# A change to a kernel

A Trainium2 kernel in raw Bass. Each change is traced through the code before it is run; then its result is given, and at the end why.

## The inputs

From the reference program:

~~~python
kernel_name = 'mk_lm_tower_d2_tok_ids512_r4_52d6c5'
~~~

The reference program's inputs, by name, type and shape:

~~~text
x: int32 [4, 1024]
mask_BS_i1_0: int32 [4, 1024]
L0_tok_tok_emb: float32 [8000, 128]
L0_tok_pos_emb: float32 [1024, 128]
L0_tok_Wq: float32 [2, 128, 128]
L0_tok_Wk: float32 [2, 128, 128]
L0_tok_Wv: float32 [2, 128, 128]
L0_tok_Wo: float32 [2, 128, 128]
L0_tok_bo: float32 [2, 128]
L0_tok_ln1_g: float32 [2, 128]
L0_tok_ln1_b: float32 [2, 128]
L0_tok_ln2_g: float32 [2, 128]
L0_tok_ln2_b: float32 [2, 128]
L0_tok_W1: float32 [2, 128, 512]
L0_tok_b1: float32 [2, 512]
L0_tok_W2: float32 [2, 512, 128]
L0_tok_b2: float32 [2, 128]
L0_attn_gamma: float32 [128]
L0_attn_beta: float32 [128]
L0_attn_w_xyz: float32 [128, 384]
L0_attn_b_xyz: float32 [384]
L0_attn_w_end: float32 [128, 128]
L0_attn_b_end: float32 [128]
L0_ffn_Wr: float32 [8, 128]
L0_ffn_W1: float32 [8, 512, 128]
L0_ffn_W2: float32 [8, 128, 512]
L1_attn_Wq: float32 [128, 128]
L1_attn_Wk: float32 [128, 64]
L1_attn_Wv: float32 [128, 64]
L1_ffn_gate_w: float32 [128, 16]
L1_ffn_gate_b: float32 [16]
L1_ffn_shared_w1: float32 [128, 192]
L1_ffn_shared_b1: float32 [192]
L1_ffn_shared_w2: float32 [96, 128]
L1_ffn_shared_b2: float32 [128]
L1_ffn_shared_act: float32 [5]
L1_ffn_expert_w1: float32 [16, 128, 192]
L1_ffn_expert_b1: float32 [16, 192]
L1_ffn_expert_w2: float32 [16, 96, 128]
L1_ffn_expert_b2: float32 [16, 128]
L1_ffn_expert_act: float32 [16, 5]
~~~

## The kernel

This version passes the check below. Parts that the changes do not touch are left out, as marked.

~~~python
from contextlib import ExitStack
import numpy as np
import concourse.bass as bass
from concourse import mybir
F32 = mybir.dt.float32
BF16 = mybir.dt.bfloat16
I32 = mybir.dt.int32
ALU = mybir.AluOpType
ACT = mybir.ActivationFunctionType
AX_X = mybir.AxisListType.X
P = 128
B, T = 4, 1024
N = B * T
CH = 512
NCH = N // CH
H, HD = 8, 16
U = B * H
VOCAB = 8000
LAYERS = 2
FF = 512
FB = FF // P
E0 = 8
E1 = 16
I1 = 96
WIN = 16
EPS = 1e-5
CREDIT = 4
SLOTS = 4
BIG = 3.0e38
OUTSIDE = -1.0e30
MASKED = -4.0e9
MASK_PARTS = (-3992977408.0, -7012352.0, -10240.0)
SCALE = 0.25
Q_PARTS = (0, 0, 1, 1, 0, 2)
K_PARTS = (0, 1, 0, 1, 2, 0)
STACK = 16 * len(Q_PARTS)
def geometry(mode):
    if mode == "window":
        qt, nt, pad = P - 2 * WIN, 12, WIN
        return dict(mode=mode, qt=qt, nt=nt, pad=pad, nq=qt * nt, nk=qt * (nt - 1) + P,
                               q_chunks=[(0, 384), (384, 384), (768, 384)],
                               k_chunks=[(0, 400), (400, 400), (800, 384)],
                               score_rows=STACK + 3, steps=3)
    return dict(mode=mode, qt=P, nt=T // P, pad=0, nq=T, nk=T,
                           q_chunks=[(0, CH), (CH, CH)], k_chunks=[(0, CH), (CH, CH)],
                           score_rows=STACK, steps=T // P)
def geometries():
    out = {}
    before = dict(calls=0, mx=0, red=0, sc=0, items=0, qk=0, chain=0)
# ... lines 50 to 65 left out
def max_steps(g):
    if g["mode"] == "window":
        return [(4 * s, 0, CH) for s in range(3)]
    out = []
    for t in range(g["nt"]):
        end = (t + 1) * P if g["mode"] == "causal" else T
        out += [(t, k0, min(CH, end - k0)) for k0 in range(0, end, CH)]
    return out
def at(n, step=1):
    return (n + CREDIT) * step
def build(nc, A):
    with ExitStack() as ctx:
        def sb(name, shape, dt=F32):
            return ctx.enter_context(nc.sbuf_tensor(name, shape, dt))
        credited = []
        def sem(name):
            return ctx.enter_context(nc.semaphore(name))
        def sems(prefix, names, dma=()):
            made = {}
            for n in list(names) + list(dma):
                made[n] = sem(f"{prefix}_{n}")
                credited.append((made[n], 16 if n in dma else 1))
            return made
        def scratch(name, shape, dt=F32):
            return nc.dram_tensor(name, shape, dt, kind="Internal").ap()
# ... lines 91 to 123 left out
        WORK = 20 * 1024 - 256
# ... lines 125 to 127 left out
            def take(shape, dt=F32, parts=P):
                n = int(np.prod(shape))
                words = n if dt in (F32, I32) else (n + 1) // 2
                v = work[0:parts, used[0]:used[0] + words]
                used[0] += words
                assert used[0] <= WORK, used[0]
                if dt != F32:
                    v = v.bitcast(dt)
                if len(shape) == 2:
                    v = v.rearrange("p (a b) -> p a b", a=shape[0])
                if len(shape) == 3:
                    v = v.rearrange("p (a b c) -> p a b c", a=shape[0], b=shape[1])
                return v
            return take
        bank = ctx.enter_context(nc.psum_tensor("bank", [P, 8, CH], F32))
# ... lines 143 to 148 left out
        s_settled = sem("settled")
        GEO = geometries()
# ... lines 151 to 153 left out
        def settled(eng):
            eng.sem_inc(s_settled, 1)
        def phase_end(eng, name, l=0):
            if name == "em":
                k = 1
            elif name in layer_phases:
                k = l * len(layer_phases) + (2 + layer_phases.index(name))
            else:
                k = 2 + LAYERS * len(layer_phases) + late_phases.index(name)
            settled(eng)
            eng.drain().then_inc(s_phase, 1)
            eng.wait_ge(s_phase, 5 * k)
            settled(eng)
        EM = sems("em", ["idx_f", "idx_T", "idx", "posed", "turned", "copied", "chain"], ["misc"])
        gathered = [sem("gathered0"), sem("gathered1")]
        take = area()
# ... lines 170 to 177 left out
        def em_sp(sp):
            sp.dma_start(em_tok, A["x"].rearrange("b (t p) -> (b t) p", p=P)).then_inc(EM["misc"], 16)
            sp.dma_start(em_pos, A["pos"].rearrange("(t p) d -> p t d", p=P)).then_inc(EM["misc"], 16)
# ... lines 181 to 193 left out
        def em_pe(pe):
            pe.wait_ge(EM["idx_f"], at(5))
            pe.transpose(bank[:, 7, 0:32], em_f, ident[0:32, 0:32]).then_inc(EM["idx_T"], 1)
            with pe.Fori(0, B) as b:
                for t in range(T // P):
                    g, n = t % 2, b * (T // P) + t
                    pe.wait_ge(EM["posed"], at(n + 1))
                    pe.wait_ge(EM["copied"], at(n + 1 - 2))
                    pe.transpose(bank[:, g, 0:P], em_sum[g], ident[:, :]).then_inc(EM["turned"], 1)
# ... lines 203 to 219 left out
        def em_act(act):
            with act.Fori(0, B) as b:
                for t in range(T // P):
                    g, n = t % 2, b * (T // P) + t
                    act.wait_ge(EM["turned"], at(n + 1))
                    act.activation(xT[:, bass.ds(n * P, P)], bank[:, g, 0:P], ACT.Copy).then_inc(EM["copied"], 1)
        LR = 4
        take = area()
# ... lines 228 to 232 left out
        LN_NAMES = ["mean", "cent", "sq", "var", "log", "rstd", "vr", "vrr", "newton", "raw", "norm", "done"]
# ... lines 234 to 246 left out
        def ln_pool(pool, S, base):
            with pool.Fori(0, NCH // LR) as i:
                for g in range(LR):
                    n = base + LR * i + g
                    t = ln_t[:, g, :]
                    pool.wait_ge(S["vr"], at(n + 1))
                    pool.tensor_tensor(t, t, ln_r[:, g, :], ALU.mult).then_inc(S["vrr"], 1)
                    pool.wait_ge(S["vrr"], at(n + 1))
                    settled(pool)
                    pool.tensor_scalar(t, t, -0.5, 1.5, ALU.mult, ALU.add).then_inc(S["newton"], 1)
        def ln_dve(v, S, base, src, gained=None):
            with v.Fori(0, NCH // LR) as i:
                for g in range(LR):
# ... lines 260 to 265 left out
                for g in range(LR):
# ... lines 267 to 269 left out
                    v.scalar_tensor_tensor(out=ln_t[:, g, :], in0=bank[:, LR + g, :], scalar=EPS,
                                           in1=ln_r[:, g, :], op0=ALU.add, op1=ALU.mult).then_inc(S["vr"], 1)
                    if gained is not None:
                        v.wait_ge(S["done"], at(gained + LR * i + g + 1 - LR))
                    v.tensor_tensor(ln_n[:, g, :], ln_c[:, g, :], ln_r[:, g, :], ALU.mult).then_inc(S["raw"], 1)
                for g in range(LR):
                    c, n = LR * i + g, base + LR * i + g
                    v.wait_ge(S["newton"], at(n + 1))
                    v.wait_ge(S["raw"], at(n + 1))
                    out = hT[:, bass.ds(c * CH, CH)] if gained is None else ln_n[:, g, :]
                    v.tensor_tensor(out, ln_n[:, g, :], ln_t[:, g, :], ALU.mult).then_inc(S["norm"], 1)
        def ln_act(act, S, base, gain):
            settled(act)
            act.preload_act_table_set("natural_log_exp_and_others")
            with act.Fori(0, NCH // LR) as i:
# ... lines 285 to 289 left out
                for g in range(LR):
# ... lines 291 to 293 left out
                    act.activation(ln_r[:, g, :], bank[:, LR + g, :], ACT.Ln,
                                   bias=eps_t[:, 0:1]).then_inc(S["log"], 1)
                for g in range(LR):
                    n = base + LR * i + g
                    act.wait_ge(S["log"], at(n + 1))
                    act.activation(ln_r[:, g, :], ln_r[:, g, :], ACT.Exp, scale=-0.5).then_inc(S["rstd"], 1)
                if gain is not None:
                    for g in range(LR):
                        act.wait_ge(S["norm"], at(base + LR * i + g + 1))
                        act.activation(hT[:, bass.ds((LR * i + g) * CH, CH)], ln_n[:, g, :], ACT.Identity,
                                       bias=gain[1], scale=gain[0]).then_inc(S["done"], 1)
        def qkv_buffers(g):
            take = area()
# ... lines 307 to 321 left out
        QB = {m: qkv_buffers(GEO[m]) for m in GEO}
        QK_NAMES = ["h", "mm", "evac", "q", "k", "chain", "m"]
        QK_DMA = ["stored", "mask", "mrows", "rope"]
        def qkv_items(g):
            items = [("q", c, w) for c, w in g["q_chunks"]] + [("k", c, w) for c, w in g["k_chunks"]]
            return items + [("v", t, 4) for t in range(0, g["nt"], 4)]
        def qkv_pool(pool, S, l, g):
            R = QB[g["mode"]]
# ... lines 330 to 343 left out
        def qkv_pe(pe, S, l, g, wq, wk, wv, wq2=None, wk2=None, bv=None):
            R = QB[g["mode"]]
# ... lines 346 to 369 left out
        def qkv_act(act, S, l, g, bq=0.0, bk=0.0):
            R = QB[g["mode"]]
# ... lines 372 to 391 left out
        def qkv_dve(v, S, l, g):
            R = QB[g["mode"]]
# ... lines 394 to 400 left out
                def link(ins):
                    ins.then_inc(S["chain"], 1)
                    count[0] += 1
                    v.wait_ge(S["chain"], at(base + count[0]))
# ... lines 405 to 433 left out
        def qkv_sp(sp, S, l, g):
            R = QB[g["mode"]]
# ... lines 436 to 440 left out
            with sp.Fori(0, B) as b:
# ... lines 442 to 447 left out
                for j, part in enumerate(Q_PARTS):
                    sp.dma_start(q_stack[bass.ds(b * H, H), j * HD:(j + 1) * HD, 0:g["nq"]],
                                 R["qp"][:, part, 0:g["nq"]]).then_inc(S["stored"], 16)
                sp.wait_ge(S["q"], at(g["before"]["qk"] + (n + 1) * (n_q + n_k)))
                for j, part in enumerate(K_PARTS):
                    sp.dma_start(k_stack[bass.ds(b * H, H), j * HD:(j + 1) * HD, 0:g["nk"]],
                                 R["kp"][:, part, 0:g["nk"]]).then_inc(S["stored"], 16)
                if g["mode"] == "window":
                    for h in range(H):
# ... lines 457 to 464 left out
        def first(g, l):
            return (g["before"]["calls"] + l) * U
# ... lines 467 to 480 left out
        AB = {m: attn_buffers(GEO[m]) for m in GEO}
        AT_NAMES = ["init", "vpad", "mx", "red", "neg", "mt", "split", "sc", "exp", "pv", "oev", "chain"]
        AT_DMA = ["load0", "load1", "load2", "load3", "row0", "row1", "row2", "row3", "z0", "z1"]
        def slot_sem(S, kind, j):
            return {"load": [S["load0"], S["load1"], S["load2"], S["load3"]], "row": [S["row0"], S["row1"], S["row2"], S["row3"]],
                    "z": [S["z0"], S["z1"]]}[kind][j]
        def scrambled(scr):
            return scr.rearrange("u d t -> u (d t)").rearrange("u (s h r) -> u s h r", s=8, h=HD)
        def attn_sp(sp, S, l, g):
            R = AB[g["mode"]]
            def load(i, j):
                u, s = 4 * i + j, slot_sem(S, "load", j)
                rows = g["score_rows"]
                sp.dma_start(R["q"][0:STACK, j, 0:g["nq"]],
                             q_stack[bass.ds(u, 1), :, 0:g["nq"]].rearrange("u r t -> (u r) t")).then_inc(s, 16)
                sp.dma_start(R["k"][0:rows, j, 0:g["nk"]],
                             k_stack[bass.ds(u, 1), 0:rows, 0:g["nk"]].rearrange("u r t -> (u r) t")).then_inc(s, 16)
                sp.dma_start(R["vc"][:, j, 0:g["nt"], :].rearrange("p t d -> p (t d)"),
                             v_flat[bass.ds(u, 1), :, 0:g["nt"] * HD].rearrange("u p x -> (u p) x")).then_inc(s, 16)
            def row(i, j):
                s = slot_sem(S, "row", j)
                sp.wait_ge(S["split"], at(first(g, l) + 4 * i + j + 1))
                for x in range(3):
                    sp.dma_start(R["q"][g["score_rows"] + x:g["score_rows"] + x + 1, j, 0:g["nq"]],
                                 R["ap"][0:g["nt"], j, x, 0:g["qt"]]).then_inc(s, 16)
            def store(i, j):
                u = 4 * i + j
                sp.wait_ge(S["oev"], at(first(g, l) + u + 1))
                for x, dst in ((0, num_scr), (32, den_scr)):
                    if g["mode"] == "causal":
                        sp.dma_start(scrambled(dst)[bass.ds(u, 1), :, :, :].rearrange("u s h r -> (u h) s r"),
                                     R["z"][x:x + HD, j % 2, 0:T].rearrange("p (s r) -> p s r", s=8)
                                     ).then_inc(slot_sem(S, "z", j % 2), 16)
                        continue
                    sp.dma_start(dst[bass.ds(u, 1), :, :].rearrange("u d t -> (u d) t"),
                                 R["z"][x:x + HD, j % 2, 0:T]).then_inc(slot_sem(S, "z", j % 2), 16)
# ... lines 517 to 534 left out
        def attn_pool(pool, S, l, g):
            R = AB[g["mode"]]
# ... lines 537 to 548 left out
        def attn_pe(pe, S, l, g):
            R = AB[g["mode"]]
            MS = max_steps(g)
            NS = len(MS) + 1
# ... lines 553 to 577 left out
            def turn_max(i, j):
                u = first(g, l) + 4 * i + j
                pe.wait_ge(S["neg"], at(u + 1))
                pe.wait_ge(S["red"], at(g["before"]["red"] + (l * U + 4 * i + j) * NS + NS - 2))
                pe.transpose(bank[0:g["nt"], (j * NS + NS - 1) % 2, 0:g["qt"]], R["m"][0:g["qt"], j, 0:g["nt"]],
                             ident[0:g["qt"], 0:g["qt"]]).then_inc(S["mt"], 1)
# ... lines 584 to 658 left out
        def attn_act(act, S, l, g):
            R = AB[g["mode"]]
# ... lines 661 to 677 left out
        def attn_dve(v, S, l, g):
            R = AB[g["mode"]]
            MS = max_steps(g)
            NS = len(MS) + 1
            def maxima(i, j):
# ... lines 683 to 695 left out
                else:
                    v.tensor_reduce(R["m"][:, j, 0:g["nt"]], R["mh"][:, j, :, :], AX_X, ALU.max).then_inc(S["neg"], 1)
                v.wait_ge(S["mt"], at(u + 1))
                mt = bank[0:g["nt"], (j * NS + NS - 1) % 2, 0:g["qt"]]
                rest = R["a"][0:g["nt"], j, 0:g["qt"]]
                part = [R["ap"][0:g["nt"], j, x, 0:g["qt"]] for x in range(3)]
                v.tensor_scalar(part[0], mt, -1.0, None, ALU.mult).then_inc(S["chain"], 1)
                v.wait_ge(S["chain"], at(3 * u + 1))
                v.scalar_tensor_tensor(out=rest, in0=mt, scalar=-1.0, in1=part[0], op0=ALU.mult,
                                       op1=ALU.subtract).then_inc(S["red"], 1)
                v.wait_ge(S["red"], at(g["before"]["red"] + (l * U + 4 * i + j) * NS + NS))
                v.tensor_copy(part[1], rest).then_inc(S["chain"], 1)
                v.wait_ge(S["chain"], at(3 * u + 2))
                v.tensor_tensor(part[2], rest, part[1], ALU.subtract).then_inc(S["chain"], 1)
                v.wait_ge(S["chain"], at(3 * u + 3))
                v.sem_inc(S["split"], 1)
# ... lines 712 to 735 left out
        take = area()
# ... lines 737 to 741 left out
        OU_NAMES = ["log", "rec", "dr", "newton", "raw", "z", "mm", "x"]
        OU_DMA = ["in0", "in1"]
        def out_sp(sp, S, l, scramble=False):
            with sp.Fori(0, B) as b:
                for g in range(2):
# ... lines 747 to 758 left out
        def out_act(act, S, l):
            settled(act)
            act.preload_act_table_set("natural_log_exp_and_others")
            with act.Fori(0, B) as b:
                for g in range(2):
                    n = l * NCH + 2 * b + g
                    act.wait_ge(S["in0"] if g == 0 else S["in1"], at(2 * (l * B + b + 1), 16))
                    act.wait_ge(S["z"], at(n + 1 - 2))
                    act.activation(ou_r[:, g, :], ou_d[:, g, :], ACT.Ln).then_inc(S["log"], 1)
                    act.wait_ge(S["log"], at(n + 1))
                    act.activation(ou_r[:, g, :], ou_r[:, g, :], ACT.Exp, scale=-1.0).then_inc(S["rec"], 1)
        def out_pool(pool, S, l):
            with pool.Fori(0, B) as b:
                for g in range(2):
                    n = l * NCH + 2 * b + g
                    pool.wait_ge(S["rec"], at(n + 1))
                    pool.wait_ge(S["z"], at(n + 1 - 2))
                    pool.tensor_tensor(ou_t[:, g, :], ou_d[:, g, :], ou_r[:, g, :], ALU.mult).then_inc(S["dr"], 1)
                    pool.wait_ge(S["dr"], at(n + 1))
                    settled(pool)
                    pool.tensor_scalar(ou_t[:, g, :], ou_t[:, g, :], -1.0, 2.0, ALU.mult, ALU.add
                                       ).then_inc(S["newton"], 1)
        def out_dve(v, S, l, bias, project=True):
            def z(n, g):
                v.wait_ge(S["rec"], at(n + 1))
                v.wait_ge(S["mm"], at(n + 1 - 2))
                v.tensor_tensor(ou_z[:, g, :], ou_n[:, g, :], ou_r[:, g, :], ALU.mult).then_inc(S["raw"], 1)
                v.wait_ge(S["raw"], at(n + 1))
                v.wait_ge(S["newton"], at(n + 1))
                v.tensor_tensor(ou_z[:, g, :], ou_z[:, g, :], ou_t[:, g, :], ALU.mult).then_inc(S["z"], 1)
            def add(n, g, c):
                x = xT[:, bass.ds(c * CH, CH)]
                if project:
                    v.wait_ge(S["mm"], at(n + 1))
                    v.scalar_tensor_tensor(out=x, in0=bank[:, g, :], scalar=bias, in1=x, op0=ALU.add,
                                           op1=ALU.add).then_inc(S["x"], 1)
                else:
                    v.wait_ge(S["z"], at(n + 1))
                    v.tensor_tensor(x, x, ou_z[:, g, :], ALU.add).then_inc(S["mm"], 1)
            with v.Fori(0, B) as b:
                n = l * NCH + 2 * b
# ... lines 800 to 803 left out
        def out_pe(pe, S, l, wo):
            with pe.Fori(0, B) as b:
                for g in range(2):
                    n = l * NCH + 2 * b + g
                    pe.wait_ge(S["z"], at(n + 1))
                    pe.wait_ge(S["x"], at(n + 1 - 2))
                    pe.matmul(bank[:, g, :], wo, ou_z[:, g, :], start=True, stop=True).then_inc(S["mm"], 1)
        take = area()
        ff_r = take([2, FB, CH])
        FF_NAMES = ["up", "act", "down", "x"]
        def ffn_pe(pe, S, l):
            def up(c, g):
                for k in range(FB):
                    pe.wait_ge(S["act"], at((l * NCH + c) * FB + k + 1 - 4))
                    pe.matmul(bank[:, k, :], w_tok1[:, k * P:(k + 1) * P], hT[:, bass.ds(c * CH, CH)],
                              start=True, stop=True).then_inc(S["up"], 1)
            def down(c, g):
                pe.wait_ge(S["x"], at(l * NCH + c + 1 - 2))
                for k in range(FB):
                    pe.wait_ge(S["act"], at((l * NCH + c) * FB + k + 1))
                    last = pe.matmul(bank[:, 4 + g, :], w_tok2[:, k, :], ff_r[:, g, k, :],
                                     start=(k == 0), stop=(k == FB - 1))
                last.then_inc(S["down"], 1)
# ... lines 827 to 835 left out
        def ffn_act(act, S, l):
            with act.Fori(0, NCH // 2) as i:
                for g in range(2):
                    c = l * NCH + 2 * i + g
                    act.wait_ge(S["down"], at(c + 1 - 2))
                    for k in range(FB):
                        act.wait_ge(S["up"], at(c * FB + k + 1))
                        act.activation(ff_r[:, g, k, :], bank[:, k, :], ACT.Relu,
                                       bias=b1_tok[:, k:k + 1]).then_inc(S["act"], 1)
        def ffn_dve(v, S, l):
            with v.Fori(0, NCH // 2) as i:
                for g in range(2):
                    v.wait_ge(S["down"], at(l * NCH + 2 * i + g + 1))
                    x = xT[:, bass.ds((2 * i + g) * CH, CH)]
                    v.scalar_tensor_tensor(out=x, in0=bank[:, 4 + g, :], scalar=vec_tok[:, 5:6], in1=x,
                                           op0=ALU.add, op1=ALU.add).then_inc(S["x"], 1)
        NT_ = N // P
        take = area()
# ... lines 854 to 857 left out
        GA_NAMES = ["mm", "lg", "turn", "tok", "chain", "shift", "exp", "gates", "rows", "copied"]
        GA_DMA = ["out"]
        def gate_views(E):
            return [x[:, 0:NT_ * E].rearrange("p (t e) -> p t e", e=E) for x in ga_buf]
        def gate_pe(pe, S, E, wr):
# ... lines 863 to 876 left out
            for x in range(NT_ * E // P):
                last = pe.transpose(bank[:, 4, x * P:(x + 1) * P], ga_buf[5][:, x * P:(x + 1) * P], ident[:, :])
            last.then_inc(S["rows"], 1)
        def gate_act(act, S, E, bias):
            with act.Fori(0, NCH // 2) as i:
                for g in range(2):
                    n = 2 * i + g
                    act.wait_ge(S["mm"], at(n + 1))
                    act.wait_ge(S["turn"], at(n + 1 - 2))
                    act.activation(ga_l[0:E, g, :], bank[0:E, g, :], ACT.Identity, bias=bias).then_inc(S["lg"], 1)
            key = gate_views(E)[1]
            act.wait_ge(S["shift"], at(1))
            act.activation(key, key, ACT.Exp).then_inc(S["exp"], 1)
        def gate_dve(v, S, E):
            lt, key, order, first, second, w = gate_views(E)
            count = [0]
            def link(ins):
                ins.then_inc(S["chain"], 1)
                count[0] += 1
                v.wait_ge(S["chain"], at(count[0]))
            def wide(x):
                return x.unsqueeze(2).broadcast_to([P, NT_, E])
            def pick(one, source, top):
                link(v.tensor_reduce(top, source, AX_X, ALU.max))
                link(v.tensor_tensor(key, source, wide(top), ALU.is_equal))
                link(v.tensor_tensor(key, key, order, ALU.mult))
                link(v.tensor_reduce(ga_m[2], key, AX_X, ALU.max))
                link(v.tensor_tensor(one, order, wide(ga_m[2]), ALU.is_equal))
# ... lines 905 to 924 left out
            link(v.reciprocal(ga_m[3], ga_m[2]))
            v.tensor_tensor(w, key, wide(ga_m[3]), ALU.mult).then_inc(S["gates"], 1)
            v.wait_ge(S["rows"], at(1))
            n = NT_ * E // P
            v.tensor_copy(ga_out[:, 0:n, :], bank[:, 4, 0:n * P].rearrange("p (a b) -> p a b", a=n)
                          ).then_inc(S["copied"], 1)
        def gate_sp(sp, S, E, scr):
            sp.wait_ge(S["copied"], at(1))
            sp.dma_start(scr.rearrange("t e p -> (t e) p").rearrange("(x r) p -> r x p", r=P),
                         ga_out[:, 0:NT_ * E // P, :]).then_inc(S["out"], 16)
            sp.wait_ge(S["out"], at(1, 16))
        take = area()
# ... lines 937 to 939 left out
        MO_NAMES = ["up", "act", "down", "t", "x"]
        MO_DMA = ["g0", "g1", "g2", "g3"]
        def moe_sp(sp, S):
            with sp.Fori(0, NCH) as c:
                for e in range(E0):
                    sp.wait_ge(S["t"], at(c * E0 + e + 1 - 4))
                    sp.dma_start(mo_g[:, e % 4, :].rearrange("p (t q) -> p t q", t=4),
                                 g0_scr[bass.ds(c * 4, 4), e, :].partition_broadcast(P)
                                 ).then_inc([S["g0"], S["g1"], S["g2"], S["g3"]][e % 4], 16)
        def moe_pe(pe, S):
            def up(c, e):
                for k in range(FB):
                    pe.wait_ge(S["act"], at((c * E0 + e) * FB + k + 1 - 4))
                    pe.matmul(bank[:, k, :], w_e1[:, e, k * P:(k + 1) * P], hT[:, bass.ds(c * CH, CH)],
                              start=True, stop=True).then_inc(S["up"], 1)
            def down(c, e):
                n = c * E0 + e
                pe.wait_ge(S["t"], at(n + 1 - 2))
                for k in range(FB):
                    pe.wait_ge(S["act"], at(n * FB + k + 1))
                    last = pe.matmul(bank[:, 4 + e % 2, :], w_e2[:, e, k, :], mo_r[:, e % 2, k, :],
                                     start=(k == 0), stop=(k == FB - 1))
                last.then_inc(S["down"], 1)
# ... lines 963 to 974 left out
        def moe_act(act, S):
            settled(act)
            act.preload_act_table(ACT.Gelu)
            with act.Fori(0, NCH) as c:
                for e in range(E0):
                    n = c * E0 + e
                    act.wait_ge(S["down"], at(n + 1 - 2))
                    for k in range(FB):
                        act.wait_ge(S["up"], at(n * FB + k + 1))
                        act.activation(mo_r[:, e % 2, k, :], bank[:, k, :], ACT.Gelu).then_inc(S["act"], 1)
        def moe_dve(v, S):
            with v.Fori(0, NCH) as c:
                for e in range(E0):
                    n = c * E0 + e
                    v.wait_ge(S["down"], at(n + 1))
                    v.wait_ge([S["g0"], S["g1"], S["g2"], S["g3"]][e % 4], at(c * 2 + e // 4 + 1, 16))
                    v.wait_ge(S["x"], at(n + 1 - 2))
                    v.tensor_tensor(mo_t[:, e % 2, :], bank[:, 4 + e % 2, :], mo_g[:, e % 4, :],
                                    ALU.mult).then_inc(S["t"], 1)
                    v.wait_ge(S["t"], at(n + 1))
                    x = xT[:, bass.ds(c * CH, CH)]
                    v.tensor_tensor(x, x, mo_t[:, e % 2, :], ALU.add).then_inc(S["x"], 1)
        E2 = E1 + 1
        ROWS = E2 * I1
        KB = -(-ROWS // P)
        GB = E1 * I1 // P
        take = area()
        sw_wg = take([ROWS])
        sw_wu = take([ROWS])
        sw_w2 = take([KB, P])
        sw_p = take([7, KB])
        sw_c = take([2, KB])
        sw_n = take([2, KB])
        sw_eb = take([P])
        sw_cw = take([CH])
        sw_g = take([4, CH])
        sw_gt = take([3, CH])
        sw_gg = take([4, CH])
        sw_sg = take([3, CH])
        sw_ut = take([3, CH])
        sw_u = take([4, CH])
        sw_t = take([2, CH])
        sw_o = take([3, CH])
        SW_NAMES = ["prep", "ones", "hg", "hu", "gt", "ut", "gg", "clip", "u", "sg", "t", "o", "down", "x"]
        SW_DMA = ["w", "g0", "g1", "g2", "g3", "cw"]
        def rows(k):
            return min(P, ROWS - k * P)
        def over(c, k, r):
            if k >= r:
                return at(c * KB + k + 1 - r)
            last = max(x for x in range(KB) if x % r == k)
            return at(c * KB + last + 1 - KB)
        def segments(k):
            out, r = [], k * P
            while r < (k + 1) * P:
                end = min((k + 1) * P, (r // I1 + 1) * I1)
                out.append((r - k * P, end - r, r // I1))
                r = end
            return out
        def swi_sp(sp, S):
            for dst, src in ((sw_wg, A["sw1g"]), (sw_wu, A["sw1u"]), (sw_w2, A["sw2"]), (sw_p, A["sact"]),
                             (sw_eb[0:E2], A["sb2"])):
                sp.dma_start(dst, src).then_inc(S["w"], 16)
            sp.wait_ge(S["ones"], at(1))
            with sp.Fori(0, NCH) as c:
                sp.wait_ge(S["down"], at(c * KB))
                sp.dma_start(sw_cw[0:E1, :].rearrange("e (t q) -> e t q", t=4),
                             g1_scr[bass.ds(c * 4, 4), :, :].rearrange("t e q -> e t q")).then_inc(S["cw"], 16)
                for k in range(GB):
                    sp.wait_ge(S["u"], at(c * KB + k + 1 - 4 if k >= 4 else c * KB + GB - 4 + k + 1 - KB))
                    for r, n, e in segments(k):
                        sp.dma_start(sw_g[r:r + n, k % 4, :].rearrange("p (t q) -> p t q", t=4),
                                     g1_scr[bass.ds(c * 4, 4), e, :].partition_broadcast(n)
                                     ).then_inc([S["g0"], S["g1"], S["g2"], S["g3"]][k % 4], 16)
        def swi_pool(pool, S):
            pool.memset(sw_cw[0:E2, :], 1.0).then_inc(S["ones"], 1)
            pool.wait_ge(S["prep"], at(5))
            with pool.Fori(0, NCH) as c:
                for k in range(KB):
                    n, m = c * KB + k, rows(k)
                    pool.wait_ge(S["gt"], at(n + 1))
                    pool.wait_ge(S["t"], over(c, k, 4))
                    settled(pool)
                    pool.tensor_scalar(sw_gg[0:m, k % 4, :], sw_gt[0:m, k % 3, :], sw_n[0:m, 0, k:k + 1],
                                       None, ALU.max).then_inc(S["gg"], 1)
                    pool.wait_ge(S["ut"], at(n + 1))
                    pool.wait_ge(S["o"], over(c, k, 4))
                    settled(pool)
                    pool.tensor_scalar(sw_u[0:m, k % 4, :], sw_ut[0:m, k % 3, :], sw_n[0:m, 1, k:k + 1],
                                       sw_p[0:m, 4, k:k + 1], ALU.max, ALU.add).then_inc(S["clip"], 1)
                    pool.wait_ge(S["clip"], at(n + 1))
                    if k < GB:
                        pool.wait_ge([S["g0"], S["g1"], S["g2"], S["g3"]][k % 4],
                                     at(2 * (c * (GB // 4) + k // 4 + 1), 16))
                        pool.tensor_tensor(sw_u[0:m, k % 4, :], sw_u[0:m, k % 4, :], sw_g[0:m, k % 4, :],
                                           ALU.mult).then_inc(S["u"], 1)
                    else:
                        pool.sem_inc(S["u"], 1)
        def swi_pe(pe, S):
            def hidden(c, k):
                m = rows(k)
                for x, (w, done, read) in enumerate(((sw_wg, S["hg"], S["gt"]), (sw_wu, S["hu"], S["ut"]))):
                    pe.wait_ge(read, over(c, k, 3))
                    pe.matmul(bank[0:m, 3 * x + k % 3, :], w[:, k * P:k * P + m],
                              hT[:, bass.ds(c * CH, CH)], start=True, stop=True).then_inc(done, 1)
            def down(c, k):
                if k == 0:
                    pe.wait_ge(S["x"], at(c))
                    pe.wait_ge(S["cw"], at(c + 1, 16))
                    pe.matmul(bank[:, 6, :], sw_eb[0:E2, :], sw_cw[0:E2, :], start=True, stop=False)
                pe.wait_ge(S["o"], at(c * KB + k + 1))
                pe.matmul(bank[:, 6, :], sw_w2[0:rows(k), k, :], sw_o[0:rows(k), k % 3, :],
                          start=False, stop=(k == KB - 1)).then_inc(S["down"], 1)
            def chunk(c, more):
                for k in range(KB):
                    if k + 3 < KB:
                        hidden(c, k + 3)
                    elif more:
                        hidden(c + 1, k + 3 - KB)
                    down(c, k)
            pe.wait_ge(S["w"], at(5, 16))
            for k in range(3):
                hidden(0, k)
            with pe.Fori(0, NCH - 1) as c:
                chunk(c, True)
            chunk(NCH - 1, False)
        def swi_act(act, S):
            act.wait_ge(S["prep"], at(1))
            act.activation(sw_c, sw_c, ACT.Exp, scale=-1.0).then_inc(S["prep"], 1)
            act.wait_ge(S["prep"], at(2))
            act.activation(sw_c, sw_c, ACT.Ln, bias=one_t[:, 0:1]).then_inc(S["prep"], 1)
            settled(act)
            act.preload_act_table(ACT.Sigmoid)
            with act.Fori(0, NCH) as c:
                for k in range(KB):
                    m = rows(k)
                    act.wait_ge(S["gg"], at(c * KB + k + 1))
                    act.wait_ge(S["t"], over(c, k, 3))
                    act.activation(sw_sg[0:m, k % 3, :], sw_gg[0:m, k % 4, :], ACT.Sigmoid,
                                   scale=sw_p[0:m, 2, k:k + 1]).then_inc(S["sg"], 1)
        def swi_dve(v, S):
            raw = sw_p[:, 5:7, :]
            v.wait_ge(S["w"], at(5, 16))
            v.scalar_tensor_tensor(out=sw_c, in0=raw, scalar=-1.0, in1=raw, op0=ALU.mult,
                                   op1=ALU.max).then_inc(S["prep"], 1)
            v.wait_ge(S["prep"], at(3))
            v.scalar_tensor_tensor(out=sw_c, in0=raw, scalar=0.0, in1=sw_c, op0=ALU.max,
                                   op1=ALU.add).then_inc(S["prep"], 1)
            v.wait_ge(S["prep"], at(4))
            v.tensor_scalar(sw_n, sw_c, -1.0, None, ALU.mult).then_inc(S["prep"], 1)
            def clip_above(c, k):
                n, m = c * KB + k, rows(k)
                for x, (ready, done, read, dst) in enumerate(((S["hg"], S["gt"], S["gg"], sw_gt),
                                                              (S["hu"], S["ut"], S["clip"], sw_ut))):
                    v.wait_ge(ready, at(n + 1))
                    v.wait_ge(read, over(c, k, 3))
                    v.tensor_scalar(dst[0:m, k % 3, :], bank[0:m, 3 * x + k % 3, :], sw_p[0:m, x, k:k + 1],
                                    sw_c[0:m, x, k:k + 1], ALU.add, ALU.min).then_inc(done, 1)
            def product(c, k):
                n, m = c * KB + k, rows(k)
                v.wait_ge(S["sg"], at(n + 1))
                v.scalar_tensor_tensor(out=sw_t[0:m, k % 2, :], in0=sw_sg[0:m, k % 3, :],
                                       scalar=sw_p[0:m, 3, k:k + 1], in1=sw_gg[0:m, k % 4, :],
                                       op0=ALU.mult, op1=ALU.mult).then_inc(S["t"], 1)
                v.wait_ge(S["t"], at(n + 1))
                v.wait_ge(S["u"], at(n + 1))
                v.wait_ge(S["down"], over(c, k, 3))
                v.tensor_tensor(sw_o[0:m, k % 3, :], sw_t[0:m, k % 2, :], sw_u[0:m, k % 4, :],
                                ALU.mult).then_inc(S["o"], 1)
            def chunk(c, more):
                for k in range(KB):
                    if k + 2 < KB:
                        clip_above(c, k + 2)
                    elif more:
                        clip_above(c + 1, k + 2 - KB)
                    product(c, k)
                v.wait_ge(S["down"], at((c + 1) * KB))
                x = xT[:, bass.ds(c * CH, CH)]
                v.tensor_tensor(x, x, bank[:, 6, :], ALU.add).then_inc(S["x"], 1)
            clip_above(0, 0)
            clip_above(0, 1)
            with v.Fori(0, NCH - 1) as c:
                chunk(c, True)
            chunk(NCH - 1, False)
        take = area()
        fi_s = take([2, CH])
        fi_o = take([2, CH])
        FI = sems("fi", ["staged", "turned", "copied"], ["out0", "out1"])
        def fin_dve(v):
            with v.Fori(0, NCH // 2) as i:
                for g in range(2):
                    v.wait_ge(FI["turned"], at(2 * i + g + 1 - 2))
                    v.tensor_copy(fi_s[:, g, :], xT[:, bass.ds((2 * i + g) * CH, CH)]).then_inc(FI["staged"], 1)
        def fin_pe(pe):
            with pe.Fori(0, NCH // 2) as i:
                for g in range(2):
                    pe.wait_ge(FI["staged"], at(2 * i + g + 1))
                    pe.wait_ge(FI["copied"], at(2 * i + g + 1 - 2))
                    for t in range(4):
                        last = pe.transpose(bank[:, g, t * P:(t + 1) * P], fi_s[:, g, t * P:(t + 1) * P], ident[:, :])
                    last.then_inc(FI["turned"], 1)
        def fin_act(act):
            with act.Fori(0, NCH // 2) as i:
                for g in range(2):
                    act.wait_ge(FI["turned"], at(2 * i + g + 1))
                    act.wait_ge(FI["out0"] if g == 0 else FI["out1"], at(i, 16))
                    act.activation(fi_o[:, g, :], bank[:, g, :], ACT.Copy).then_inc(FI["copied"], 1)
        def fin_sp(sp):
            with sp.Fori(0, NCH // 2) as i:
                for g in range(2):
                    sp.wait_ge(FI["copied"], at(2 * i + g + 1))
                    sp.dma_start(A["out"][bass.ds((2 * i + g) * CH, CH), :].rearrange("(t q) d -> q t d", q=P),
                                 fi_o[:, g, :].rearrange("p (t d) -> p t d", t=4)
                                 ).then_inc(FI["out0"] if g == 0 else FI["out1"], 16)
            sp.wait_ge(FI["out0"], at(NCH // 2, 16))
            sp.wait_ge(FI["out1"], at(NCH // 2, 16))
        win, full, causal = (GEO[m] for m in ("window", "full", "causal"))
        LN = sems("ln", LN_NAMES)
        QKV = sems("qkv", QK_NAMES, QK_DMA)
        AT = sems("attn", AT_NAMES, AT_DMA)
        OT, O0, O1 = (sems(x, OU_NAMES, OU_DMA) for x in ("out_tok", "out_a0", "out_a1"))
        FT = sems("ffn_tok", FF_NAMES)
        G0, G1 = (sems(x, GA_NAMES, GA_DMA) for x in ("gate0", "gate1"))
        MO = sems("moe", MO_NAMES, MO_DMA)
        SW = sems("swi", SW_NAMES, SW_DMA)
        RE = sems("res", ["x"])
        v_flat = v_scr.rearrange("b h p x -> (b h) p x")
        N_W = 11
        ln_at = lambda k: NCH * k
        def vt(i):
            return vec_tok[:, i:i + 1]
        def va(i):
            return vec_a0[:, i:i + 1]
        def started(eng):
            eng.wait_ge(s_credit, 1)
            eng.wait_ge(s_const, 2)
        block = ctx.enter_context(nc.Block())
        @block.sync
        def _(sp):
            started(sp)
            em_sp(sp)
            for dst, src in ((w_a0, A["a0_w"]), (vec_a0, A["a0_v"]), (bv_a0, A["a0_bv"]), (w_a1, A["a1_w"]),
                             (wr0, A["wr0"]), (wr1, A["wr1"]), (br1, A["br1"]), (w_e1, A["e1"]), (w_e2, A["e2"])):
                sp.dma_start(dst[:], src).then_inc(s_w, 16)
            phase_end(sp, "em")
            with sp.Fori(0, LAYERS) as l:
                for dst, src in ((w_tok, A["tok_w"]), (w_tok1, A["tok_w1"]), (w_tok2, A["tok_w2"]),
                                 (vec_tok, A["tok_v"]), (b1_tok, A["tok_b1"])):
                    shape = "o p a b -> (o p) a b" if len(dst.shape) == 3 else "o p a -> (o p) a"
                    s = src[bass.ds(l, 1)]
                    sp.dma_start(dst[:], s.rearrange(shape)).then_inc(s_wl, 16)
                phase_end(sp, "ln1", l)
                qkv_sp(sp, QKV, l, win)
# ... lines 1228 to 1262 left out
        def _(pool):
# ... lines 1264 to 1276 left out
            pool.wait_ge(s_const, 1)
            def keep(m, pattern, base, mult):
                return pool.affine_select(out=m, in_=m, compare_op=ALU.is_ge, fill=OUTSIDE, base=base,
                                          pattern=pattern, channel_multiplier=mult)
            qt = P - 2 * WIN
            order = [0]
            def link(ins):
                ins.then_inc(s_pool, 1)
                order[0] += 1
                pool.wait_ge(s_pool, order[0])
# ... lines 1287 to 1393 left out
        def _(v):
# ... lines 1395 to 1413 left out
            with v.Fori(0, NCH) as c:
                x = xT[:, bass.ds(c * CH, CH)]
                v.tensor_tensor(x, x, hT[:, bass.ds(c * CH, CH)], ALU.add).then_inc(RE["x"], 1)
            v.wait_ge(RE["x"], at(NCH))
            phase_end(v, "res")
# ... lines 1419 to 1499 left out
def rope_tables():
    t = np.arange(T, dtype=np.float64)
    out = []
    for d in (P, P // 2):
        i = np.arange(d // 2, dtype=np.float64)
        theta = 10000.0 ** (-(2.0 * (i - 1.0))) / d
        ang = t[:, None] * theta[None, :]
        cos, sin = np.cos(ang).astype(np.float32), np.sin(ang).astype(np.float32)
        c = np.repeat(cos, 2, axis=1).T
        s = np.stack([sin, -sin], axis=-1).reshape(T, d).T
        out.append((c, s))
    return out
def kernel(**inputs):
# ... lines 1513 to 1516 left out
    def pack(*arrays):
        return np.ascontiguousarray(np.stack(arrays, axis=-1))
    def blocks(rows):
        short = -len(rows) % P
        rows = np.concatenate([rows, np.zeros((short, rows.shape[1]), rows.dtype)])
        return rows.reshape(-1, P, rows.shape[1]).transpose(1, 0, 2)
    def columns(w, order):
        return w[:, order]
# ... lines 1525 to 1560 left out
    for name, v in arrays.items():
        v = np.ascontiguousarray(v)
        sent[f"in_{name}"] = v
        aps[name] = nc.dram_tensor(f"in_{name}", v.shape, _mybir.dt.from_np(v.dtype), kind="ExternalInput").ap()
    aps["out"] = nc.dram_tensor("out", (N, P), _mybir.dt.float32, kind="ExternalOutput").ap()
# ... lines 1566 to 1569 left out
~~~

## The check

Each version is built for the chip and then run in the instruction-level simulator with its race detector on. The run must end, and the outputs must be finite and agree with the reference within bounds. A version can fail by a data race, a semaphore race, a deadlock, NaN or inf, wrong values, a read of memory that it has not written, or a refusal by the build. The simulator fills memory that was never written with NaN and refuses most reads of bytes that still belong to an earlier tile. The race detector takes semaphore waits and drains, with what follows from them, as order. Queue order serves between TensorE's matmuls and transposes, except in the row-tile case below; on another engine it does not order a compute instruction's write after an earlier compute instruction's read, whatever the distance. It also counts as data races, when nothing orders them, two engines on one PSUM bank and 32-partition quadrant, reads included; two matmuls from different row tiles of one tiling mode into one bank and quadrant; and two Pool instructions in which different Q7 cores both read or both write the same 16 partitions, the cores being counted from each operand's start partition. A wait on an engine's compute instruction covers its earlier compute instructions. Most reads of SBUF or PSUM bytes last written under another tensor's name are refused, padding included.

## Change 1, to the kernel above

~~~diff
--- before.py
+++ after.py
@@ -1009,10 +1009,10 @@
         sw_cw = take([CH])
         sw_g = take([4, CH])
         sw_gt = take([3, CH])
-        sw_gg = take([4, CH])
+        sw_gg = take([5, CH])
         sw_sg = take([3, CH])
         sw_ut = take([3, CH])
-        sw_u = take([4, CH])
+        sw_u = take([5, CH])
         sw_t = take([2, CH])
         sw_o = take([3, CH])
         SW_NAMES = ["prep", "ones", "hg", "hu", "gt", "ut", "gg", "clip", "u", "sg", "t", "o", "down", "x"]
@@ -1023,6 +1023,15 @@
             if k >= r:
                 return at(c * KB + k + 1 - r)
             last = max(x for x in range(KB) if x % r == k)
+            return at(c * KB + last + 1 - KB)
+        def slot(k, r):
+            return k % r if k < GB else r
+        def over_slot(c, k, r):
+            if k >= GB:
+                return at(c * KB)
+            if k >= r:
+                return at(c * KB + k + 1 - r)
+            last = max(x for x in range(GB) if x % r == k)
             return at(c * KB + last + 1 - KB)
         def segments(k):
             out, r = [], k * P
@@ -1041,35 +1050,20 @@
                 sp.dma_start(sw_cw[0:E1, :].rearrange("e (t q) -> e t q", t=4),
                              g1_scr[bass.ds(c * 4, 4), :, :].rearrange("t e q -> e t q")).then_inc(S["cw"], 16)
                 for k in range(GB):
-                    sp.wait_ge(S["u"], at(c * KB + k + 1 - 4 if k >= 4 else c * KB + GB - 4 + k + 1 - KB))
+                    sp.wait_ge(S["u"], at(c * GB + k + 1 - 4))
                     for r, n, e in segments(k):
                         sp.dma_start(sw_g[r:r + n, k % 4, :].rearrange("p (t q) -> p t q", t=4),
                                      g1_scr[bass.ds(c * 4, 4), e, :].partition_broadcast(n)
                                      ).then_inc([S["g0"], S["g1"], S["g2"], S["g3"]][k % 4], 16)
         def swi_pool(pool, S):
             pool.memset(sw_cw[0:E2, :], 1.0).then_inc(S["ones"], 1)
-            pool.wait_ge(S["prep"], at(5))
             with pool.Fori(0, NCH) as c:
-                for k in range(KB):
-                    n, m = c * KB + k, rows(k)
-                    pool.wait_ge(S["gt"], at(n + 1))
-                    pool.wait_ge(S["t"], over(c, k, 4))
-                    settled(pool)
-                    pool.tensor_scalar(sw_gg[0:m, k % 4, :], sw_gt[0:m, k % 3, :], sw_n[0:m, 0, k:k + 1],
-                                       None, ALU.max).then_inc(S["gg"], 1)
-                    pool.wait_ge(S["ut"], at(n + 1))
-                    pool.wait_ge(S["o"], over(c, k, 4))
-                    settled(pool)
-                    pool.tensor_scalar(sw_u[0:m, k % 4, :], sw_ut[0:m, k % 3, :], sw_n[0:m, 1, k:k + 1],
-                                       sw_p[0:m, 4, k:k + 1], ALU.max, ALU.add).then_inc(S["clip"], 1)
-                    pool.wait_ge(S["clip"], at(n + 1))
-                    if k < GB:
-                        pool.wait_ge([S["g0"], S["g1"], S["g2"], S["g3"]][k % 4],
-                                     at(2 * (c * (GB // 4) + k // 4 + 1), 16))
-                        pool.tensor_tensor(sw_u[0:m, k % 4, :], sw_u[0:m, k % 4, :], sw_g[0:m, k % 4, :],
-                                           ALU.mult).then_inc(S["u"], 1)
-                    else:
-                        pool.sem_inc(S["u"], 1)
+                for k in range(GB):
+                    pool.wait_ge(S["clip"], at(c * KB + k + 1))
+                    pool.wait_ge([S["g0"], S["g1"], S["g2"], S["g3"]][k % 4],
+                                 at(2 * (c * (GB // 4) + k // 4 + 1), 16))
+                    pool.tensor_tensor(sw_u[:, k % 4, :], sw_u[:, k % 4, :], sw_g[:, k % 4, :],
+                                       ALU.mult).then_inc(S["u"], 1)
         def swi_pe(pe, S):
             def hidden(c, k):
                 m = rows(k)
@@ -1103,15 +1097,32 @@
             act.activation(sw_c, sw_c, ACT.Exp, scale=-1.0).then_inc(S["prep"], 1)
             act.wait_ge(S["prep"], at(2))
             act.activation(sw_c, sw_c, ACT.Ln, bias=one_t[:, 0:1]).then_inc(S["prep"], 1)
-            settled(act)
             act.preload_act_table(ACT.Sigmoid)
-            with act.Fori(0, NCH) as c:
+            def move(c, k):
+                for x, (ready, done, read, dst) in enumerate(((S["hg"], S["gt"], S["gg"], sw_gt),
+                                                              (S["hu"], S["ut"], S["clip"], sw_ut))):
+                    m = rows(k)
+                    act.wait_ge(ready, at(c * KB + k + 1))
+                    act.wait_ge(read, over(c, k, 3))
+                    act.activation(dst[0:m, k % 3, :], bank[0:m, 3 * x + k % 3, :], ACT.Identity,
+                                   bias=sw_p[0:m, x, k:k + 1]).then_inc(done, 1)
+            def chunk(c, more):
                 for k in range(KB):
+                    if k + 2 < KB:
+                        move(c, k + 2)
+                    elif more:
+                        move(c + 1, k + 2 - KB)
                     m = rows(k)
                     act.wait_ge(S["gg"], at(c * KB + k + 1))
-                    act.wait_ge(S["t"], over(c, k, 3))
-                    act.activation(sw_sg[0:m, k % 3, :], sw_gg[0:m, k % 4, :], ACT.Sigmoid,
+                    act.wait_ge(S["t"], over_slot(c, k, 2))
+                    act.activation(sw_sg[0:m, slot(k, 2), :], sw_gg[0:m, slot(k, 4), :], ACT.Sigmoid,
                                    scale=sw_p[0:m, 2, k:k + 1]).then_inc(S["sg"], 1)
+            act.wait_ge(S["prep"], at(8))
+            move(0, 0)
+            move(0, 1)
+            with act.Fori(0, NCH - 1) as c:
+                chunk(c, True)
+            chunk(NCH - 1, False)
         def swi_dve(v, S):
             raw = sw_p[:, 5:7, :]
             v.wait_ge(S["w"], at(5, 16))
@@ -1122,37 +1133,44 @@
                                    op1=ALU.add).then_inc(S["prep"], 1)
             v.wait_ge(S["prep"], at(4))
             v.tensor_scalar(sw_n, sw_c, -1.0, None, ALU.mult).then_inc(S["prep"], 1)
-            def clip_above(c, k):
+            for x, part in enumerate((sw_n[:, 1, :], sw_c[:, 1, :], sw_p[:, 1, :])):
+                v.wait_ge(S["prep"], at(5 + x))
+                v.tensor_tensor(part, part, sw_p[:, 4, :], ALU.add).then_inc(S["prep"], 1)
+            v.wait_ge(S["prep"], at(8))
+            def clip(c, k):
                 n, m = c * KB + k, rows(k)
-                for x, (ready, done, read, dst) in enumerate(((S["hg"], S["gt"], S["gg"], sw_gt),
-                                                              (S["hu"], S["ut"], S["clip"], sw_ut))):
-                    v.wait_ge(ready, at(n + 1))
-                    v.wait_ge(read, over(c, k, 3))
-                    v.tensor_scalar(dst[0:m, k % 3, :], bank[0:m, 3 * x + k % 3, :], sw_p[0:m, x, k:k + 1],
-                                    sw_c[0:m, x, k:k + 1], ALU.add, ALU.min).then_inc(done, 1)
+                v.wait_ge(S["gt"], at(n + 1))
+                v.wait_ge(S["t"], over_slot(c, k, 4))
+                v.tensor_scalar(sw_gg[0:m, slot(k, 4), :], sw_gt[0:m, k % 3, :], sw_c[0:m, 0, k:k + 1],
+                                sw_n[0:m, 0, k:k + 1], ALU.min, ALU.max).then_inc(S["gg"], 1)
+                v.wait_ge(S["ut"], at(n + 1))
+                v.wait_ge(S["o"], over_slot(c, k, 4))
+                v.tensor_scalar(sw_u[0:m, slot(k, 4), :], sw_ut[0:m, k % 3, :], sw_c[0:m, 1, k:k + 1],
+                                sw_n[0:m, 1, k:k + 1], ALU.min, ALU.max).then_inc(S["clip"], 1)
             def product(c, k):
                 n, m = c * KB + k, rows(k)
                 v.wait_ge(S["sg"], at(n + 1))
-                v.scalar_tensor_tensor(out=sw_t[0:m, k % 2, :], in0=sw_sg[0:m, k % 3, :],
-                                       scalar=sw_p[0:m, 3, k:k + 1], in1=sw_gg[0:m, k % 4, :],
+                v.scalar_tensor_tensor(out=sw_t[0:m, k % 2, :], in0=sw_sg[0:m, slot(k, 2), :],
+                                       scalar=sw_p[0:m, 3, k:k + 1], in1=sw_gg[0:m, slot(k, 4), :],
                                        op0=ALU.mult, op1=ALU.mult).then_inc(S["t"], 1)
                 v.wait_ge(S["t"], at(n + 1))
-                v.wait_ge(S["u"], at(n + 1))
+                if k < GB:
+                    v.wait_ge(S["u"], at(c * GB + k + 1))
                 v.wait_ge(S["down"], over(c, k, 3))
-                v.tensor_tensor(sw_o[0:m, k % 3, :], sw_t[0:m, k % 2, :], sw_u[0:m, k % 4, :],
+                v.tensor_tensor(sw_o[0:m, k % 3, :], sw_t[0:m, k % 2, :], sw_u[0:m, slot(k, 4), :],
                                 ALU.mult).then_inc(S["o"], 1)
             def chunk(c, more):
                 for k in range(KB):
                     if k + 2 < KB:
-                        clip_above(c, k + 2)
+                        clip(c, k + 2)
                     elif more:
-                        clip_above(c + 1, k + 2 - KB)
+                        clip(c + 1, k + 2 - KB)
                     product(c, k)
                 v.wait_ge(S["down"], at((c + 1) * KB))
                 x = xT[:, bass.ds(c * CH, CH)]
                 v.tensor_tensor(x, x, bank[:, 6, :], ALU.add).then_inc(S["x"], 1)
-            clip_above(0, 0)
-            clip_above(0, 1)
+            clip(0, 0)
+            clip(0, 1)
             with v.Fori(0, NCH - 1) as c:
                 chunk(c, True)
             chunk(NCH - 1, False)
~~~

### Trace

**Step 1, the hunks in order.**
(a) `sw_gg` and `sw_u` grow from 4 to 5 slots.
(b) New helpers `slot` and `over_slot` map k=12 to a private slot.
(c) SP's wait on `u` now counts GB per chunk.
(d) Pool loses `wait_ge(S["prep"], at(5))`, both `tensor_scalar` clips with their waits on `gt`, `t`, `ut`, `o`, its `settled` calls and the `sem_inc` of `u`. It keeps the multiply by `sw_g`.
(e) ACT loses one `settled`. It gains `move`, which reads banks 0-5 into `sw_gt`/`sw_ut`, and a skewed loop.
(f) DVE adds three `prep` operations on `sw_n`, `sw_c`, `sw_p`. `clip` replaces `clip_above`, and `product` changes slots and waits.

**Step 2, constants and space.** ROWS = 17*96 = 1632, KB = 13, GB = 12, rows(12) = 96. Words: 1632+1632+1664 = 4928; +91+26+26+128+512 = 5711; `sw_g` 2048 gives 7759; `sw_gt` 1536 gives 9295; `sw_gg` 2560 gives 11855; `sw_sg` and `sw_ut` give 14927; `sw_u` 2560 gives 17487; `sw_t` 1024 gives 18511; `sw_o` 1536 gives 20047. In bytes that is 80188 against 80896 for WORK = 20224 words. It fits by 708 bytes if the unprinted `area` starts at 0.

**Step 3, are the `over_slot` thresholds right?** With r=4, k=0..3 take last = 8..11. For (c,0) the count is 13c-4, so previous-chunk item 8 (ordinal 13(c-1)+9) is done. That was slot 0's last user, because k=12 now sits in slot 4. A middle case, k=7, gives 13c+4: item 3 done. k=12 gives 13c: the previous item 12 done. With r=2, k=0 takes last 10 and k=1 takes 11; k=12 uses `sw_sg` slot 2 of 3. The smallest value is `over_slot(0,0,4)`: -4+4 = 0, a wait that is already met. No threshold is negative.

**Step 4, SP and `sw_g`.** `at(c * GB + k + 1 - 4)`: since 12%4 = 0, the slot's previous user is always four Pool multiplies back, across chunks too. At c=0,k=0 the value is 1, met by the credit of 4. At c=1,k=0 it is at(9), which is multiply 8 of chunk 0, slot 0. Every 128-row block crosses one multiple of 96 (block 0 splits 96+32, block 1 64+64, block 2 32+96), so two DMAs per item match `at(2 * (c * 3 + k//4 + 1), 16)`. Only the multiply now raises `u`, past the credit of 4, so the new numbering is consistent with `c * GB + k + 1` in `product`.

**Step 5, Pool's removed waits.** The multiply reads `sw_u` after `S["clip"]` at c*KB+k+1, which DVE's second `tensor_scalar` raises. It no longer touches `sw_n`, `sw_p`, `sw_gt` or `sw_gg`, so `prep`, `gt` and `ut` are not needed there. Full 128 partitions are right for k<12. Operands are fp32 in SBUF with matching partitions on each core.

**Step 6, constants and values.** `prep`: DVE 1, ACT 2, ACT 3, DVE 4, DVE 5, then waits at 5, 6, 7 raise 6, 7, 8. `sw_n` is -c before row 1 of each gains `sw_p` row 4. The old result was max(min(up+p1, c1), -c1)+p4. The new one is max(min(up+p1+p4, c1+p4), -c1+p4), equal up to rounding. The gate row is untouched. Adding to `sw_c` after the `sw_n` instruction has read it is covered by the wait at 5. ACT reads biases only after `at(8)`, and so does DVE's `clip`.

**Step 7, ACT `move`.** ACT may read PSUM, and it writes fp32 SBUF with a [m,1] bias. It waits `hg`/`hu` for the matmul, and PE's `wait_ge(read, over(c, k, 3))` on `gt`/`ut` protects the bank until ACT has read it. k=12 and the next k=0 share bank 0 and `sw_gt` slot 0: over(c+1,0,3) = 13(c+1), so item 12 must be moved and clipped first. DVE now reads only bank 6, after `down`; PE rewrites it after `x`. No bank is met by two engines without a wait. Identity under the Sigmoid table: the Trainium skill's ScalarE page says cheap functions such as identity are in every set.

**Step 8, the dropped `settled(act)`.** It was a bare `sem_inc` with no wait, so it never waited for the Ln activation to finish. No printed line waits on `s_settled`. The preload now directly follows an activation, with no wait between. Whether the builder wants something there is not shown; nothing printed says so.

**Step 9, does product(c,12) lose its order on `sw_u`?** Formerly `u` covered DVE's read through Pool. Now k=12 has no `u` wait, and no DVE line waits on `clip`. However `v.wait_ge(S["t"], at(n + 1))` waits for the `scalar_tensor_tensor` of item 12, issued after clip(c,12) on the same DVE queue. A wait on a compute instruction covers its engine's earlier compute instructions, so the write is ordered. `sw_gg` slot 4 is ordered through gg, ACT, sg.

**Step 10, slot reuse.** `clip` rewrites `sw_gg` after `t` of the old item; that product waited on `sg`, so the sigmoid read is finished as well. `sw_u` is rewritten after `o`, whose instruction followed `u`, so Pool's write is ordered. `sw_sg` is rewritten after `t`. `sw_t` slots: the wait on `t` of item k-1 covers the read of item k-2. From k=12 to the next k=0, both slot 0, `wait_ge(S["down"], at((c + 1) * KB))` implies PE saw `o` of item 12.

**Step 11, can it deadlock?** Start: PE hidden 0,1,2; ACT move 0,1; DVE clip 0,1; ACT move 2, sigmoid 0; DVE clip 2, product 0. Middle k: move(k+2) needs clip(k-1), which DVE issues in trip k-3; sigmoid(k) needs product(k-2) and clip(k). clip(k+2) needs move(k+2), whose hidden(k+2) is in PE trip k-1 after down(k-2). Boundary: PE trip 10 hidden(c+1,0) needs move(c,12) of ACT trip 10, whose hidden(c,12) came in PE trip 9. move(c+1,0) in ACT trip 11 needs clip(c,12) of DVE trip 10, which precedes product 10. clip(c+1,0) in trip 11 needs items up to 8, finished. DVE's closing wait needs down 12; before it, hidden(c+1,2) needs only move 11. SP waits for down 13c before feeding chunk c, and only product(c,·) needs it. In the last chunk no next-chunk calls are made on ACT, DVE or PE. No cycle appears.

**Step 12, weighing.** The riskiest new access is product(c,12) reading `sw_u` slot 4 without `u`; the wait on `t` at n+1 closes it. Remaining doubt lies in the unprinted `area` start and the preload without `settled`. The forecast is that the version passes.

Verdict before the run: it passes the check (chance of passing: 88 in 100).

### Result

The version passed the check.

## Why change 1 passed

A near version failed with a semaphore race:

~~~text
SemaphoreRace: DVE (I-11025) waits for semaphore $240 swi_u >= 14, which can be met by Pool (I-2707) (incremented it to 14) and also by Pool (I-2718) (incremented it to 17): on hardware the wait may pass after either.
~~~

From that version to this one (the hunks that bear on the fault; 3 others are left out):

~~~diff
--- before.py
+++ after.py
@@ -1042,5 +1051,5 @@
                              g1_scr[bass.ds(c * 4, 4), :, :].rearrange("t e q -> e t q")).then_inc(S["cw"], 16)
                 for k in range(GB):
-                    sp.wait_ge(S["u"], at(c * KB + k + 1 - 4 if k >= 4 else c * KB + GB - 4 + k + 1 - KB))
+                    sp.wait_ge(S["u"], at(c * GB + k + 1 - 4))
                     for r, n, e in segments(k):
                         sp.dma_start(sw_g[r:r + n, k % 4, :].rearrange("p (t q) -> p t q", t=4),
@@ -1056,5 +1065,4 @@
                     pool.tensor_tensor(sw_u[:, k % 4, :], sw_u[:, k % 4, :], sw_g[:, k % 4, :],
                                        ALU.mult).then_inc(S["u"], 1)
-                pool.sem_inc(S["u"], 1)
         def swi_pe(pe, S):
             def hidden(c, k):
@@ -1133,21 +1141,22 @@
                 n, m = c * KB + k, rows(k)
                 v.wait_ge(S["gt"], at(n + 1))
-                v.wait_ge(S["t"], over(c, k, 4))
-                v.tensor_scalar(sw_gg[0:m, k % 4, :], sw_gt[0:m, k % 3, :], sw_c[0:m, 0, k:k + 1],
+                v.wait_ge(S["t"], over_slot(c, k, 4))
+                v.tensor_scalar(sw_gg[0:m, slot(k, 4), :], sw_gt[0:m, k % 3, :], sw_c[0:m, 0, k:k + 1],
                                 sw_n[0:m, 0, k:k + 1], ALU.min, ALU.max).then_inc(S["gg"], 1)
                 v.wait_ge(S["ut"], at(n + 1))
-                v.wait_ge(S["o"], over(c, k, 4))
-                v.tensor_scalar(sw_u[0:m, k % 4, :], sw_ut[0:m, k % 3, :], sw_c[0:m, 1, k:k + 1],
+                v.wait_ge(S["o"], over_slot(c, k, 4))
+                v.tensor_scalar(sw_u[0:m, slot(k, 4), :], sw_ut[0:m, k % 3, :], sw_c[0:m, 1, k:k + 1],
                                 sw_n[0:m, 1, k:k + 1], ALU.min, ALU.max).then_inc(S["clip"], 1)
             def product(c, k):
                 n, m = c * KB + k, rows(k)
                 v.wait_ge(S["sg"], at(n + 1))
-                v.scalar_tensor_tensor(out=sw_t[0:m, k % 2, :], in0=sw_sg[0:m, k % 3, :],
-                                       scalar=sw_p[0:m, 3, k:k + 1], in1=sw_gg[0:m, k % 4, :],
+                v.scalar_tensor_tensor(out=sw_t[0:m, k % 2, :], in0=sw_sg[0:m, slot(k, 2), :],
+                                       scalar=sw_p[0:m, 3, k:k + 1], in1=sw_gg[0:m, slot(k, 4), :],
                                        op0=ALU.mult, op1=ALU.mult).then_inc(S["t"], 1)
                 v.wait_ge(S["t"], at(n + 1))
-                v.wait_ge(S["u"], at(n + 1))
+                if k < GB:
+                    v.wait_ge(S["u"], at(c * GB + k + 1))
                 v.wait_ge(S["down"], over(c, k, 3))
-                v.tensor_tensor(sw_o[0:m, k % 3, :], sw_t[0:m, k % 2, :], sw_u[0:m, k % 4, :],
+                v.tensor_tensor(sw_o[0:m, k % 3, :], sw_t[0:m, k % 2, :], sw_u[0:m, slot(k, 4), :],
                                 ALU.mult).then_inc(S["o"], 1)
             def chunk(c, more):
~~~

The easiest break was the count on `u`. DVE's `product` takes `u` as proof that Pool's multiply of its item has finished, so an increment that its wait did not count must be ordered after the wait or after the increments that the wait counted. Here, past the credit of 4, only `pool.tensor_tensor(...).then_inc(S["u"], 1)` raises it. SP and DVE count 12 per chunk (`c * GB + k + 1`), and item 12 does not wait on `u`.

The near version kept a bare `pool.sem_inc(S["u"], 1)` after the 12 multiplies. With the credit of 4, a wait for 14 is item 9 of chunk 0, the tenth multiply. The 12 multiplies reach only 16, so the increment to 17, the thirteenth, is that bare one (I-2718). It follows no wait for the last multiplies, so it can stand in for the tenth and let DVE read an unmultiplied `sw_u`.

The rule comes from the message, and the Trainium skill's PSUM page agrees: a sequencer-only increment waits for dispatch, not completion. The kernel before the change also had this `sem_inc`. There `pool.wait_ge(S["clip"], at(n + 1))` on Pool's own item-12 clip came first and covered the earlier multiplies. With the clips moved to DVE that protection is gone. Item 12's `sw_u` is now ordered by `v.wait_ge(S["t"], at(n + 1))`, which covers the earlier clip on DVE.

The trace in hindsight. The forecast was right. Steps 4 and 9 decided it: "Only the multiply now raises `u`", and the wait on `t` covers item 12's clip. The trace never asked what a bare increment on `u` would do, so it used the right facts without naming the race.

Step 11 is false in "only product(c,·) needs it": SP's chunk feed also fills `sw_cw`, and `down(c, 0)` waits `S["cw"]` at `at(c + 1, 16)`. The `sw_cw` transfer comes first in the chunk and waits only for 13c increments of `down`, all from earlier chunks, so no cycle arises.

Step 2 rested on the left-out `area`, and step 8 on unseen builder behaviour at the preload. The pass settles both for the build and the simulator, not for a chip.

To carry over. When compute moves off an engine that also issues a bare `sem_inc`, check which completion wait preceded that increment. If it left with the compute, the increment can be counted in place of an unfinished instruction, unless it is still ordered after the wait or after the increments that the wait counted, so recount every wait on that semaphore.
